# A change to a kernel

A Trainium2 kernel in raw Bass. Each change is traced through the code before it is run; then its result is given, and at the end why.

## The inputs

The reference program's inputs, by name, type and shape:

~~~text
L0_attn_x: float32 [1, 1024, 256]
L0_attn_wq: float32 [256, 256]
L0_attn_wk: float32 [256, 256]
L0_attn_wv: float32 [256, 256]
L0_attn_wo: float32 [256, 256]
L0_ffn_gate_weight: float32 [64, 256]
L0_ffn_w_gate: float32 [64, 256, 96]
L0_ffn_w_up: float32 [64, 256, 96]
L0_ffn_w_down: float32 [64, 96, 256]
~~~

## The kernel

This version passes the check below. Parts that the changes do not touch are left out, as marked.

~~~python
from contextlib import ExitStack
import concourse.bass as bass
from concourse import mybir
F32 = mybir.dt.float32
F32R = mybir.dt.float32r
BF16 = mybir.dt.bfloat16
I32 = mybir.dt.int32
U32 = mybir.dt.uint32
ALU = mybir.AluOpType
ACT = mybir.ActivationFunctionType
AX = mybir.AxisListType
P = 128
N = 1024
D = 256
NT = N // P
DC = D // P
H = 16
DK = D // H
HG = 4
G = H // HG
VW = 32
VC = 20
E = 64
K = 8
I = 96
W_ROW = DC * 2 * I
EXTRA = 32
EXTRA_BITS = 5
CAP = P + EXTRA
EG = 4
NG = E // EG
XR = 272
ID, WEIGHT = D, D + 1
XROWS = N * K + 2 * P
SPILL_UNITS = 2 * P
TURN = 21
SPILL_TURNS = 3
BIG = float(1 << 20)
GBUFS = 4
MASKED = -1.0e30
TAKEN = -3.0e38
EPS = 1e-5
LN_BATCHES = (0, 2, 5, NT)
BOUNDED = "the table is made of experts clamped to E - 1"
B_BANKS, PV_BANK, A_BANKS = (0, 1, 2), 3, (5, 6, 7)
RING, GU_BANKS, X_BANK, EXTRA_BANK = (0, 1, 2), (3, 4, 5), 6, 7
HALF = N // 2
CT = NT // 2
NEG_LAG = 2
LEAD, LEAD_STEPS, LAST_STEPS = 48, 8, 4
WORK = HG * NT * (NT + 1) // 2
PACE = {(0, 0): WORK + 8, (0, 1): WORK + 104, (1, 0): 2 * WORK + 8, (1, 1): 2 * WORK + 72}
STAGE_DMAS = 5
SLOTS = 3
BEFORE_EXPERTS = 2
def a_units(i):
    if i < CT:
        low, width = [], (i + 1) * P
    else:
        low, width = [((j,), 0, HALF, False) for j in range(HG)], (i + 1 - CT) * P
    heads = min(HG, HALF // width)
    return low + [(tuple(range(j, j + heads)), HALF if i >= CT else 0, width, True) for j in range(0, HG, heads)]
def attention_steps():
    return [(c, kt) for c in range(2) for kt in reversed(range((c + 1) * CT))]
STEPS = attention_steps()
NS = len(STEPS)
def span(step):
    c, kt = STEPS[step]
    return c, kt, max(kt * P, c * HALF), (c + 1) * HALF
def attention_order():
    stream = []
    for g in range(G):
        for c in range(2):
            for n, i in enumerate(reversed(range(c * CT, (c + 1) * CT))):
                units = a_units(i)
                for u, (heads, _, width, _) in enumerate(units):
                    stream.append((len(heads) * width // P, [("max", g, i, u)]))
                    if u == NEG_LAG - 1 and n == 0 and (g, c) != (0, 0):
                        stream.append((0, [("neg", g, 0) if c else ("neg", g - 1, 1)]))
    stream.append((0, [("neg", G - 1, 1)]))
    at, taken = {}, [0]
    def fill(key, share):
        here = at[key] = []
        while stream and (taken[0] < share or stream[0][0] == 0):
            work, units = stream.pop(0)
            taken[0] += work
            here += units
        return here
    for step in range(LEAD_STEPS):
        fill((-1, step, 0), LEAD * (step + 1) // LEAD_STEPS)
    done = LEAD
    for g in range(G):
        if g == BEFORE_EXPERTS:
            for m in range(E):
                fill(("experts", m), done + (G * WORK - done) * (m + 2) // E)
        for step, (c, _) in enumerate(STEPS):
            for j in range(HG):
                goal = PACE.get((g, c), G * WORK)
                before = done if c == 0 else PACE.get((g, 0), G * WORK)
                n, of = (step * HG + j, CT * HG) if c == 0 else ((step - CT) * HG + j, NT * HG)
                here = fill((g, step, j), before + (goal - before) * (n + 1) // of)
                if j == 0:
                    here += {(g, 6): [("post", g, 0)], (g, 1): [("post", g - 1, 1)] if g else [],
                             (0, 5): [("table", 0), ("table", 1)],
                             (2, 3): [("attq", 0, 0)], (2, 4): [("outp", 0, 0)], (2, 5): [("outp", 0, 1)],
                             (2, 8): [("attq", 0, 1)], (2, 9): [("outp", 0, 2)], (2, 10): [("outp", 0, 3)],
                             (3, 8): [("attq", 1, 0)], (3, 9): [("outp", 1, 0)], (3, 10): [("outp", 1, 1)],
                             }.get((g, step), [])
        done = PACE.get((g, 1), G * WORK)
    for step, last in enumerate(([], [("post", G - 1, 1)], [("attq", 1, 1)], [("outp", 1, 2), ("outp", 1, 3)])):
        at[(G, step, 0)] = last
    return at
def ring_order():
    order = [("x", 0, 0), ("x", 0, 1)]
    for n in range(NG):
        for p in range(2):
            order += [("x", n + 1, p)] if n + 1 < NG else []
            order += [("y", n, p)]
    return order
def build(nc, x, cos, sin, w_in, w_out, w_gu, w_down, out):
    ctx = ExitStack()
    with ctx:
        def sb(name, shape, dt=F32):
            return ctx.enter_context(nc.sbuf_tensor(name, shape, dt))
        def sem(name):
            return ctx.enter_context(nc.semaphore(name))
        def dram(name, shape, dt=F32):
            return nc.dram_tensor(name, shape, dt).ap()
        WIN = 3 * D + E
        LUMP = 2 * P
        qk_parts = dram("qk_parts", [2 * D, 2, N])
        xd = dram("expert_rows", [XROWS, XR])
        yd = dram("rank_results", [N * K, D])
        x_sb = sb("x_sb", [P, NT, D])
        rows_sb = [sb(f"rows{a}", [P, NT * XR]) for a in range(2)]
        rows, rows_twin = (r[:, :].rearrange("p (t d) -> p t d", d=XR) for r in rows_sb)
        w_out_sb = sb("w_out_sb", [P, DC, D])
        ident = sb("ident", [P, P])
        ones = sb("ones", [P, P])
        ident_b = sb("ident_b", [P, P], BF16)
        ones_b = sb("ones_b", [P, P], BF16)
        zero_b = sb("zero_b", [P, P], BF16)
        before_b = sb("before_b", [P, P], BF16)
        mask_kq = sb("mask_kq", [P, P], BF16)
        fill_b = sb("fill_b", [P, 512], BF16)
        zero = sb("zero", [P, 512])
        part = sb("part", [P, 1])
        stats = sb("stats", [P, NT, 6])
        moments = sb("moments", [P, NT, 2])
        rstd = sb("rstd", [P, NT])
        var_eps = sb("var_eps", [P, NT])
        minus_half = sb("minus_half", [P, NT])
        v_aug = sb("v_aug", [P, NT, H, VC])
        mx = sb("mx", [P, 2, 2, HG, CT])
        mx_low = sb("mx_low", [P, 2, HG, CT])
        neg_hi = sb("neg_hi", [HG * CT, 2, 2, P], F32R)
        neg_lo = sb("neg_lo", [HG * CT, 2, 2, P], F32R)
        att_raw = sb("att_raw", [P, N])
        rec = sb("rec", [P, 4, HG])
        att = sb("att", [P, NT, D])
        routing = sb("routing", [P, 3, NT * E])
        logits, slot_map, weight_map = (routing[:, a, :].rearrange("p (t e) -> p t e", e=E) for a in range(3))
        top_v = sb("top_v", [P, NT, K])
        chosen = sb("chosen", [P, NT, E], BF16)
        top_s = sb("top_s", [P, NT])
        top_r = sb("top_r", [P, NT])
        slot_f = sb("slot_f", [P, NT, K])
        slot_i = sb("slot_i", [P, NT, K], I32)
        expert_at = sb("expert_at", [P, E])
        hi_f = sb("hi_f", [P, NT, K])
        lo_f = sb("lo_f", [P, NT, K])
        at_i = sb("at_i", [P, NT, K], I32)
        at_f = sb("at_f", [P, NT, K])
        meta = sb("meta", [P, NT, K, 2])
        cnt = sb("cnt", [P, E])
        c_end = sb("c_end", [P, E])
        first_row = sb("first_row", [P, E])
        first_i = sb("first_i", [1, E], I32)
        part_i = sb("part_i", [P, 2], I32)
        lane = sb("lane", [P, 2])
        lane_f = sb("lane_f", [P, 1])
        drop = sb("drop", [P, NG, EG + 1])
        drop_spill = sb("drop_spill", [P, SPILL_UNITS // EG])
        drop_now = sb("drop_now", [P, 1])
        dst = sb("dst", [P, 4, EG + 1], I32)
        w_slot = sb("w_slot", [P, 4, EG + 1])
        n_i = sb("n_i", [P, 2, E], I32)
        n_e = sb("n_e", [P, E])
        vectors = sb("vectors", [P, 4, E])
        columns = sb("columns", [P, 4])
        unit_at = sb("unit_at", [P, SPILL_UNITS])
        steps_f = sb("steps_f", [P, SPILL_TURNS])
        steps_i = sb("steps_i", [P, 1], I32)
        att_flat = att[:, :, :].rearrange("p t d -> p (t d)")
        spread = att_flat[:, 0:3 * SPILL_UNITS]
        inside = att_flat[:, 3 * SPILL_UNITS:4 * SPILL_UNITS]
        rest = att_flat[:, 4 * SPILL_UNITS:5 * SPILL_UNITS]
        picked = att_flat[:, 5 * SPILL_UNITS:6 * SPILL_UNITS].rearrange("p (v e) -> p v e", e=E)
        table_e = att_flat[0:1, 6 * SPILL_UNITS:7 * SPILL_UNITS].bitcast(I32)
        table_gi = routing[0:1, :, :].rearrange("p a n -> p (a n)")[:, 0:3 * SPILL_UNITS].bitcast(I32).rearrange("p (u a) -> p u a", a=3)
        y_sum = rows_sb[1][:, 0:D]
        attT_first = rows_sb[0][:, 0:N]
        attT = rows_sb[0][:, N:2 * N]
        front = ExitStack()
        def front_sb(name, shape, dt=F32):
            return front.enter_context(nc.sbuf_tensor(name, shape, dt))
        cos_sb = front_sb("cos_sb", [P, NT, DK])
        sin_sb = front_sb("sin_sb", [P, NT, DK])
        w_in_sb = front_sb("w_in_sb", [P, DC, WIN])
        xnT = front_sb("xnT", [P, DC, N])
        rope_c = front_sb("rope_c", [P, 2, 2 * D])
        rope_s = front_sb("rope_s", [P, 2, 2 * D])
        qk_rot = front_sb("qk_rot", [P, 2, 2 * D])
        front.close()
        probs = sb("probs", [P, 4, HG, HALF])
        probs_flat = probs[:, :, :, :].rearrange("p b h n -> p (b h n)")
        g_first = sb("gate_up_first", [P, EG * W_ROW])
        at = [EG * W_ROW, EG * D, (EG + 1) * XR]
        wgu = [g_first[:, :], probs_flat[:, 0:at[0]]]
        wdn = [rows_sb[0][:, 0:EG * D], probs_flat[:, at[0]:at[0] + at[1]]]
        xe = [rows_sb[1][:, 0:(EG + 1) * XR], probs_flat[:, at[0] + at[1]:sum(at)]]
        xe = [b.rearrange("p (e d) -> p e d", d=XR) for b in xe]
        key_at, key_hi, key_lo, key_rest = (att_flat[:, a * NT * E:(a + 1) * NT * E].rearrange("p (t e) -> p t e", e=E)
                                            for a in range(4))
        slot0 = [sb("qz0", [P, 2, HG, HALF], F32R), sb("kz0", [P, 2, HG, HALF], F32R)]
        second = ExitStack()
        slot1 = [second.enter_context(nc.sbuf_tensor(name, [P, 2, HG, HALF], F32R)) for name in ("qz1", "kz1")]
        second.close()
        work = sb("work", [P, 2 * 2 * HG * HALF])
        xT_size, y_size = EG * DC * CAP, EG * D
        xT = [work[:, b * xT_size:(b + 1) * xT_size].rearrange("p (e c n) -> p e c n", e=EG, c=DC) for b in range(2)]
        y_at = 2 * xT_size
        y_sb = [work[:, y_at + b * y_size:y_at + (b + 1) * y_size] for b in range(2)]
        yx_at = y_at + 2 * y_size
        yx_sb = [work[:, yx_at + b * D:yx_at + (b + 1) * D] for b in range(2)]
        h_at = yx_at + 2 * D
        def hidden_part(n):
            return work[0:I, h_at + n * CAP:h_at + (n + 1) * CAP]
# ... lines 239 to 243 left out
        part_hi = third.enter_context(nc.sbuf_tensor("part_hi", [P, 2, 4, LUMP], F32R))
        part_lo = third.enter_context(nc.sbuf_tensor("part_lo", [P, 2, 4, LUMP], F32R))
# ... lines 246 to 249 left out
        ps = ctx.enter_context(nc.psum_tensor("ps", [P, 8, 512], F32))
# ... lines 251 to 324 left out
        s_ysc = [sem(f"results_scattered{b}") for b in range(2)]
        s_sX = sem("spill_transposed")
        s_sXe = sem("spill_xT_ready")
        s_sgu = sem("spill_gate_up")
        s_sth = sem("spill_tanh")
        s_ssg = sem("spill_silu")
        s_sh = sem("spill_hidden")
        s_sdn = sem("spill_down")
        s_sye = sem("spill_result")
        s_ssc = sem("spill_results_scattered")
        s_sbeg = sem("spill_scatter_begun")
        s_all = sem("all_results_scattered")
        s_sdst = sem("spill_addressed")
        s_g = [sem(f"results_gathered{b}") for b in range(GBUFS)]
        s_sum = sem("ranks_summed")
        s_comb = sem("token_tile_combined")
        s_out = sem("stored")
        CONSTS = 12
        SPILL_LOADS = 16 * 3 * EG
        CLEARS = (4, 4, 2)
        a_at = attention_order()
        a_order = [unit for units in a_at.values() for unit in units]
        a_no = {unit: n for n, unit in enumerate(a_order)}
        places = list(a_at)
        a_before = sum(len(a_at[key]) for key in places[:places.index(("experts", 0))])
        a_after = a_before + sum(len(a_at[("experts", m)]) for m in range(E))
        neg_order = [unit[1:] for unit in a_order if unit[0] == "neg"]
        negs_before = sum(unit[0] == "neg" for unit in a_order[:a_before])
        negs_of = [[unit[1:] for m in range(n * EG, (n + 1) * EG) for unit in a_at[("experts", m)] if unit[0] == "neg"]
                   for n in range(NG)]
        bank_of = [X_BANK if a_before <= n < a_after else A_BANKS[n % len(A_BANKS)] for n in range(len(a_order))]
        ring = ring_order()
        ring_no = {turn: n for n, turn in enumerate(ring)}
        def a_bank(unit):
            return ps[:, bank_of[a_no[unit]], :]
        def b_no(g, step, j):
            return (g * NS + step) * HG + j
        def head_rows(tile, g, j, tile_no, rows_):
            c, t = divmod(tile_no, CT)
            return tile[g % SLOTS][0:rows_, c, j, t * P:(t + 1) * P]
        def ring_bank(kind, n, p):
            return ps[:, RING[ring_no[(kind, n, p)] % len(RING)], :]
        def wait_ring(eng, kind, n, p):
            turn = ring_no[(kind, n, p)] - len(RING)
            if turn >= 0:
                was, m, q = ring[turn]
                eng.wait_ge(s_Xe[q], m + 1) if was == "x" else eng.wait_ge(s_ye, 2 * m + q + 1)
        def gate_up_bank(m):
            return ps[0:I, GU_BANKS[m % len(GU_BANKS)], :]
        def token_half(tile, c, row=64):
            return tile[row:P, c, :, :].rearrange("p h n -> p (h n)")
        def loop_groups(eng, more, body):
            with eng.Fori(1, SPILL_TURNS + 1) as turn:
                with eng.If(turn <= more):
                    with eng.Fori(0, TURN) as u:
                        body(turn * TURN + u + (1 - TURN))
        def load_more(eng):
            return eng.value_load(steps_i[0:1, 0:1], min_val=0, max_val=SPILL_TURNS)
        block = ctx.enter_context(nc.Block())
        @block.sync
        def _(sp):
            xv = x.rearrange("(t p) d -> t p d", p=P)
            w_in_rows = w_in.rearrange("(c p) n -> p c n", p=P)
            for t in range(NT):
                sp.dma_start(x_sb[:, t, :], xv[t]).then_inc(s_x[t], 16)
                if t == 1:
                    sp.dma_start(w_in_sb[:, :, 0:2 * D], w_in_rows[:, :, 0:2 * D]).then_inc(s_wqk, 16)
                    sp.dma_start(w_in_sb[:, :, 2 * D:WIN], w_in_rows[:, :, 2 * D:WIN]).then_inc(s_wload, 16)
            sp.dma_start(w_out_sb[:, :, :], w_out.rearrange("(c p) n -> p c n", p=P)).then_inc(s_wload, 16)
            def store_parts(m):
                for w, (tile, ready) in enumerate(((part_hi, s_hi), (part_lo, s_lo))):
                    sp.wait_ge(ready, 2 * m + 2)
                    sp.dma_start(qk_parts[:, w, :].rearrange("(b p) n -> p b n", p=P)[:, :, m * LUMP:(m + 1) * LUMP],
                                 tile[:, m % 2, :, :].bitcast(F32)).then_inc(s_parts[m % 2], 16)
            def stage(g, c):
                n = slice(c * HALF, (c + 1) * HALF)
                f = D + g * HG * DK
                sp.wait_ge(s_clear[g % SLOTS], CLEARS[g % SLOTS])
                parts = qk_parts[f:f + HG * DK, :, n]
                for r, step, src in ((0, 1, parts), (32, 2, parts[:, 1:2]), (33, 2, parts[:, 0:1])):
                    sp.dma_start(kz[g % SLOTS][r:r // 32 * 32 + 32:step, c, :, :].bitcast(F32),
                                 src.rearrange("(j f) w n -> (f w) j n", j=HG)).then_inc(s_staged[g % SLOTS][c], 16)
                f = g * HG * DK
                for r in (0, 32):
                    sp.dma_start(qz[g % SLOTS][r:r + 2 * DK, c, :, :].bitcast(F32),
                                 qk_parts[f:f + HG * DK, :, n].rearrange("(j f) w n -> (f w) j n", j=HG),
                                 ).then_inc(s_staged[g % SLOTS][c], 16)
            def place_negmax(g, c):
                sp.wait_ge(s_neg, neg_order.index((g, c)) + 1)
                for r, src in ((96, neg_hi), (97, neg_lo)):
                    sp.dma_start(qz[g % SLOTS][r:r + 1, c, :, :].bitcast(F32).rearrange("o h (i q) -> o (h i) q", q=P),
                                 src[:, g % 2, c, :].bitcast(F32)).then_inc(s_negd[g % SLOTS][c], 16)
            for m in range(NT // 2):
                store_parts(m)
                if m == 1:
                    for b in range(2):
                        sp.wait_ge(s_parts[b], 32)
                    stage(0, 0)
            for b in range(2):
                sp.wait_ge(s_parts[b], 64)
            stage(0, 1)
            stage(1, 0)
            stage(1, 1)
            def load_gate_up(n):
                sp.dma_start(wgu[n % 2], w_gu[n].rearrange("p e w -> p (e w)")).then_inc(s_wg[n % 2], 16)
            def load_down(n):
                sp.dma_start(wdn[n % 2][0:I, :], w_down[n].rearrange("i e d -> i (e d)")).then_inc(s_wd[n % 2], 16)
            def registers(table, top):
                _, v = nc.values_load_multi_w_load_instructions(
                    table, engines=[mybir.EngineType.SP], min_val=0, max_val=top,
                    skip_runtime_bounds_check_because=BOUNDED)
                return v
            def load_rows(n):
                b = n % 2
                at = registers(first_i[0:1, n * EG:(n + 1) * EG], N * K)
                for e in range(EG):
                    sp.dma_start(xe[b][:, e, :], xd[bass.ds(at[e], P), :]).then_inc(s_xm[b], 16)
                for e in range(EG):
                    sp.dma_start(xe[b][e * EXTRA:(e + 1) * EXTRA, EG, :],
                                 xd[bass.ds(at[e] + P, EXTRA), :]).then_inc(s_xx[b], 16)
            def stage_last():
                sp.wait_ge(s_bp, b_no(0, NS - 1, HG - 1) + 1)
                stage(3, 0)
                stage(3, 1)
            place_negmax(*neg_order[0])
            load_gate_up(0)
            place_negmax(*neg_order[1])
            stage(2, 0)
            stage(2, 1)
            for g, c in neg_order[2:negs_before]:
                place_negmax(g, c)
            stage_last()
            for a in range(2):
                sp.wait_ge(s_scat[a], 16 * NT * K // 2)
            sp.wait_ge(s_first, 1)
            sp.wait_ge(s_filled, 16)
            load_rows(0)
            load_down(0)
            sp.wait_ge(s_pv, BEFORE_EXPERTS * NS)
            load_rows(1)
            load_gate_up(1)
            load_down(1)
            def load_spill(s):
                v = registers(table_gi[0:1, bass.ds(s * EG, EG), :], N * K)
                for e in range(EG):
                    n, i = (nc.s_assert_within(v[3 * e + a], 0, top, skip_runtime_bounds_check_because=BOUNDED)
                            for a, top in ((0, NG - 1), (1, EG - 1)))
                    sp.dma_start(wgu[0][:, e * W_ROW:(e + 1) * W_ROW],
                                 w_gu[bass.ds(n, 1), :, bass.ds(i, 1), :].rearrange("a p b w -> (a p) (b w)"),
                                 ).then_inc(s_spill, 16)
                    sp.dma_start(wdn[0][0:I, e * D:(e + 1) * D],
                                 w_down[bass.ds(n, 1), :, bass.ds(i, 1), :].rearrange("a p b w -> (a p) (b w)"),
                                 ).then_inc(s_spill, 16)
                    sp.dma_start(xe[0][e * EXTRA:(e + 1) * EXTRA, EG, :],
                                 xd[bass.ds(v[3 * e + 2], EXTRA), :]).then_inc(s_spill, 16)
            for n in range(NG):
                sp.wait_ge(s_gu, EG * (n + 1))
                if n + 2 < NG:
                    load_gate_up(n + 2)
                if n == 0:
                    sp.wait_ge(s_X, 2)
                    sp.wait_ge(s_Xx, 1)
                    sp.wait_ge(s_dst, 2)
                    load_rows(2)
                if n + 1 < NG:
                    sp.wait_ge(s_X, 2 * n + 4)
                    sp.wait_ge(s_Xx, n + 2)
                    sp.wait_ge(s_dst, 2 * n + 4)
                if n + 3 < NG:
                    load_rows(n + 3)
                sp.wait_ge(s_dn, 2 * n + 2)
                sp.wait_ge(s_dnx, n + 1)
                if n + 2 < NG:
                    load_down(n + 2)
                if n == NG - 2:
                    sp.wait_ge(s_table, 2)
                    load_spill(0)
                for g, c in negs_of[n]:
                    place_negmax(g, c)
            more = load_more(sp)
            def spill_group(s):
                sp.wait_ge(s_ssc, s * 16)
                sp.dma_start(drop_now[:, 0:1], drop_spill[:, bass.ds(s, 1)]).then_inc(s_spill, 16)
                load_spill(s)
            loop_groups(sp, more, spill_group)
            for b in range(2):
                sp.wait_ge(s_ysc[b], 16 * (EG + 1) * NG // 2)
            sp.wait_ge(s_ssc, more * (16 * TURN) + 16)
            sp.sem_inc(s_all, 1)
            for t in range(NT):
                sp.wait_ge(s_res, NT // 2 + t // 2 + 1)
                sp.wait_ge(s_comb, t + 1)
                sp.dma_start(out.rearrange("(t p) d -> t p d", p=P)[t], x_sb[:, t, :]).then_inc(s_out, 16)
            sp.wait_ge(s_out, 16 * NT)
        @block.gpsimd
        def _(pool):
            chained = [0]
            def link(ins):
                chained[0] += 1
                ins.then_inc(s_pchain, 1)
                pool.wait_ge(s_pchain, chained[0])
            pool.memset(zero[:, :], 0.0).then_inc(s_zero, 1)
            link(pool.memset(ident[:, :], 0.0))
            pool.affine_select(out=ident[:, :], in_=ident[:, :], compare_op=ALU.not_equal, fill=1.0, base=0,
                               pattern=[[-1, P]], channel_multiplier=1).then_inc(s_ident, 1)
            link(pool.memset(minus_half[:, :], -0.5))
            def spare_keys(b, w):
                pool.memset(token_half(kz[b], w, 0).bitcast(F32), 1.0).then_inc(s_clear[b], 1)
            def spare_queries(b, w):
                pool.memset(token_half(qz[b], w, 0).bitcast(F32), 0.0).then_inc(s_clear[b], 1)
            spare_keys(0, 0)
            for n, (lo, hi) in enumerate(zip(LN_BATCHES, LN_BATCHES[1:])):
                pool.wait_ge(s_var, hi)
                pool.tensor_tensor(rstd[:, lo:hi], var_eps[:, lo:hi], minus_half[:, lo:hi], ALU.pow).then_inc(s_rstd, 1)
                if n == 0:
                    spare_keys(0, 1)
                    pool.memset(ones[:, :], 1.0).then_inc(s_ones, 1)
            def constants(n):
                if n == 0:
                    link(pool.memset(ident_b[:, :], 0.0))
                    pool.affine_select(out=ident_b[:, :], in_=ident_b[:, :], compare_op=ALU.not_equal, fill=1.0, base=0,
                                       pattern=[[-1, P]], channel_multiplier=1).then_inc(s_const, 1)
                    pool.memset(ones_b[:, :], 1.0).then_inc(s_const, 1)
                    pool.memset(zero_b[:, :], 0.0).then_inc(s_const, 1)
                if n == 1:
                    link(pool.memset(before_b[:, :], 1.0))
                    pool.affine_select(out=before_b[:, :], in_=before_b[:, :], compare_op=ALU.is_gt, fill=0.0, base=0,
                                       pattern=[[1, P]], channel_multiplier=-1).then_inc(s_const, 1)
                if n == 2:
                    link(pool.memset(mask_kq[:, :], 0.0))
                    pool.affine_select(out=mask_kq[:, :], in_=mask_kq[:, :], compare_op=ALU.is_ge, fill=MASKED, base=0,
                                       pattern=[[1, P]], channel_multiplier=-1).then_inc(s_const, 1)
                if n == 3:
                    pool.memset(fill_b[:, :], 0.0).then_inc(s_const, 1)
                if n == 4:
                    pool.iota(part[:, :], [[0, 1]], base=0, channel_multiplier=1,
                              allow_small_or_imprecise_dtypes=True).then_inc(s_const, 1)
                    pool.iota(part_i[:, 0:1], [[0, 1]], base=0, channel_multiplier=1).then_inc(s_const, 1)
                    pool.iota(expert_at[:, :], [[4, E]], base=4, channel_multiplier=0,
                              allow_small_or_imprecise_dtypes=True).then_inc(s_const, 1)
                    pool.iota(unit_at[:, :], [[EXTRA, SPILL_UNITS]], base=0, channel_multiplier=0,
                              allow_small_or_imprecise_dtypes=True).then_inc(s_const, 1)
                    pool.iota(meta[:, :, :, 0], [[P * K, NT], [1, K]], base=0, channel_multiplier=K,
                              allow_small_or_imprecise_dtypes=True).then_inc(s_const, 1)
                if n == 6:
                    for copy in (rows, rows_twin):
                        pool.memset(copy[:, :, D:XR], 0.0).then_inc(s_pad, 1)
                if n == 5 and VC > DK + 1:
                    link(pool.memset(v_aug[:, :, :, DK + 1:VC], 0.0))
                if n == 5:
                    pool.memset(v_aug[:, :, :, DK:DK + 1], 1.0).then_inc(s_const, 1)
            for t in range(NT):
                pool.wait_ge(s_rope, 3 * (t + 1))
                if t >= 2:
                    pool.wait_ge(s_qkT, t - 1)
                pool.tensor_tensor(qk_rot[:, t % 2, :], rope_c[:, t % 2, :], rope_s[:, t % 2, :],
                                   ALU.add).then_inc(s_rot, 1)
                constants(t)
            for w in range(2):
                spare_keys(1, w)
                spare_queries(1, w)
            by_expert_at = expert_at[:, :].rearrange("p (a e) -> p a e", a=1).to_broadcast([P, NT, E])
# ... lines 587 to 608 left out
            def scatter(source, at, signal):
                pool.indirect_dma_start(yd[:, :], bass.IndirectOffsetOnAxis(ap=at, axis=0), source, None,
                                        bounds_check=N * K - 1, oob_is_err=False).then_inc(signal, 16)
# ... lines 612 to 620 left out
            def spill_group(s):
                pool.wait_ge(s_sye, s + 1)
                pool.sem_inc(s_sbeg, 1)
                scatter(yx_sb[0], dst[:, 0, EG:EG + 1], s_ssc)
# ... lines 625 to 636 left out
        def _(act):
# ... lines 638 to 640 left out
            def zeros(lo, hi, n):
                return zero[lo:hi, :].rearrange("p (a n) -> p a n", a=1).to_broadcast([hi - lo, n, 512])
            act.dma_start(xd[N * K:XROWS, :].rearrange("(a p) d -> p a d", p=P),
                          zero[:, 0:XR].rearrange("p (a n) -> p a n", a=1).to_broadcast([P, 2, XR])).then_inc(s_filled, 16)
            def spare_queries(b, w):
                act.activation(token_half(qz[b], w).rearrange("p (a n) -> p a n", n=512), zeros(64, P, HG),
                               ACT.Copy).then_inc(s_clear[b], 1)
            spare_queries(0, 0)
            spare_queries(0, 1)
            def xT_out(t):
                act.wait_ge(s_xT, t + 1)
                act.activation(xnT[:, :, t * P:(t + 1) * P],
                               ps[:, t % 2, 0:DC * P].rearrange("p (c n) -> p c n", n=P), ACT.Copy).then_inc(s_xTe, 1)
            def v_out(t):
                act.wait_ge(s_projv, t + 1)
                bank = ps[:, 4 + t % 2, :]
                act.activation(logits[:, t, :], bank[:, D:D + E], ACT.Copy)
                act.activation(v_aug[:, t, :, 0:DK], bank[:, 0:D].rearrange("p (h c) -> p h c", c=DK),
                               ACT.Copy).then_inc(s_vlog, 1)
            def hi_out(t):
                m = t // 2
                act.wait_ge(s_qkT, t + 1)
                if m >= 2:
                    act.wait_ge(s_parts[m % 2], 32 * (m // 2))
                act.activation(part_hi[:, m % 2, :, t % 2 * P:(t % 2 + 1) * P],
                               ps[:, 6 + t % 2, :].rearrange("p (b n) -> p b n", n=P), ACT.Copy).then_inc(s_hi, 1)
# ... lines 667 to 683 left out
            def exps(g, step, j):
                _, _, lo, hi = span(step)
                turn = g * NS + step
                if turn >= 4:
                    act.wait_ge(s_pv, turn - 3)
                n = b_no(g, step, j)
                act.wait_ge(s_bp, n + 1)
                here = slice(lo % HALF, (hi - 1) % HALF + 1)
                act.activation(probs[:, turn % 4, j, here], ps[:, B_BANKS[n % len(B_BANKS)], here],
                               ACT.Exp, scale=DK ** -0.5).then_inc(s_be, 1)
            def att_out(g, c):
                act.wait_ge(s_pv, g * NS + (CT if c == 0 else NS))
                if g >= 1:
                    act.wait_ge(s_ap, a_no[("post", g - 1, c)] + 1)
                act.activation(att_raw[:, c * HALF:(c + 1) * HALF], ps[:, PV_BANK + c, :], ACT.Copy).then_inc(s_acc, 1)
            def tanh(m):
                act.wait_ge(s_gu, m + 1)
                act.activation(th[m % 3], gate_up_bank(m)[:, 0:CAP], ACT.Tanh, scale=0.5).then_inc(s_th, 1)
            def xT_pair(n):
                act.wait_ge(s_X, n * 2 + 1)
                if n >= 2:
                    act.wait_ge(s_gu, EG * (n - 1))
                act.activation(xT[n % 2][:, 0:2, :, 0:P],
                               ring_bank("x", n, 0).rearrange("p (e c n) -> p e c n", e=2, c=DC),
                               ACT.Copy).then_inc(s_Xe[0], 1)
# ... lines 709 to 721 left out
            def spare_result(n):
                act.wait_ge(s_dnx, n + 1)
                act.activation(yx_sb[n % 2], ps[:, EXTRA_BANK, D:2 * D], ACT.Copy,
                               scale=w_slot[:, n % 4, EG:EG + 1]).then_inc(s_yxe, 1)
# ... lines 726 to 751 left out
            for g in range(G):
                if g == BEFORE_EXPERTS:
                    att_out(g - 1, 1)
                    experts()
                for step in range(NS):
                    for j in range(HG):
                        exps(g, step, j)
                    if step == CT:
                        att_out(g, 0)
                    if g > 0 and step == 0 and g != BEFORE_EXPERTS:
                        att_out(g - 1, 1)
            att_out(G - 1, 1)
        @block.tensor
        def _(pe):
            def x_transpose(t):
                pe.wait_ge(s_xn, t + 1)
                if t >= 2:
                    pe.wait_ge(s_xTe, t - 1)
                for c in range(DC):
                    last = pe.transpose(ps[:, t % 2, c * P:(c + 1) * P], rows[:, t, c * P:(c + 1) * P], ident[:, :])
                last.then_inc(s_xT, 1)
            def project(t):
                pe.wait_ge(s_xTe, t + 1)
                if t >= 2:
                    pe.wait_ge(s_rope, 3 * (t - 1))
                for c in range(DC):
                    last = pe.matmul(ps[:, 2 + t % 2, 0:2 * D], xnT[:, c, t * P:(t + 1) * P],
                                     w_in_sb[:, c, 0:2 * D], start=(c == 0), stop=(c == DC - 1))
                last.then_inc(s_proj, 1)
            def project_v(t):
                if t >= 2:
                    pe.wait_ge(s_vlog, t - 1)
                for c in range(DC):
                    last = pe.matmul(ps[:, 4 + t % 2, 0:WIN - 2 * D], xnT[:, c, t * P:(t + 1) * P],
                                     w_in_sb[:, c, 2 * D:WIN], start=(c == 0), stop=(c == DC - 1))
                last.then_inc(s_projv, 1)
            def qk_transpose(t):
                pe.wait_ge(s_rot, t + 1)
                if t >= 2:
                    pe.wait_ge(s_lo, t - 1)
                for b in range(4):
                    last = pe.transpose(ps[:, 6 + t % 2, b * P:(b + 1) * P], qk_rot[:, t % 2, b * P:(b + 1) * P],
                                        ident[:, :])
                last.then_inc(s_qkT, 1)
# ... lines 796 to 809 left out
            def counts():
                pe.wait_ge(s_chosen, 1)
                for t in range(NT):
                    pe.matmul(ps[:, 3, 0:E], ones_b[:, :], chosen[:, t, :], start=(t == 0), stop=(t == NT - 1))
                for t in range(NT):
                    for s in range(t + 1):
                        last = pe.matmul(ps[:, 4, t * E:(t + 1) * E], before_b[:, :] if s == t else ones_b[:, :],
                                         chosen[:, s, :], start=(s == 0), stop=(s == t))
                last.then_inc(s_cnt, 1)
            counts()
            pe.wait_ge(s_lo, NT)
            def a_free(unit):
                n = a_no[unit]
                same_bank = [m for m in range(n) if bank_of[m] == bank_of[n]]
                if same_bank:
                    pe.wait_ge(s_ad, same_bank[-1] + 1)
                return a_bank(unit)
# ... lines 827 to 841 left out
            def neg_transpose(g, c):
                bank = a_free(("neg", g, c))
                if c == 1:
                    pe.wait_ge(s_mx, g + 1)
                else:
                    pe.wait_ge(s_ad, a_no[("max", g, 0, 0)] + 1)
                pe.transpose(bank[0:HG * CT, 0:P], mx[:, g % 2, c, :, :].rearrange("p h i -> p (h i)"),
                             ident[:, :]).then_inc(s_ap, 1)
# ... lines 850 to 875 left out
            def post(g, q):
                bank = a_free(("post", g, q))
                pe.wait_ge(s_acc, 2 * g + q + 1)
                for t in range(4):
                    last = pe.transpose(bank[:, t * P:(t + 1) * P], att_raw[:, (4 * q + t) * P:(4 * q + t + 1) * P],
                                        ident[:, :])
                last.then_inc(s_ap, 1)
            def spread_columns(q):
                bank = a_free(("table", q))
                pe.wait_ge(s_ones, 1)
                pe.wait_ge(s_spread, 1)
                lo, hi = ((0, 2 * SPILL_UNITS), (2 * SPILL_UNITS, 3 * SPILL_UNITS))[q]
                pe.matmul(bank[:, 0:hi - lo], ones[:, :], spread[:, lo:hi], start=True, stop=True).then_inc(s_ap, 1)
            def att_transposes(h, q):
                bank = a_free(("attq", h, q))
                pe.wait_ge(s_att, 2 * (2 * h + 1) + q + 1)
                for t in range(CT):
                    last = pe.transpose(bank[:, t * P:(t + 1) * P], att[:, q * CT + t, h * P:(h + 1) * P], ident[:, :])
                last.then_inc(s_ap, 1)
            def out_pair(h, m):
                bank = a_free(("outp", h, m))
                pe.wait_ge(s_ad, a_no[("attq", h, m // 2)] + 1)
                for t in (2 * m, 2 * m + 1):
                    last = pe.matmul(bank[:, t % 2 * D:(t % 2 + 1) * D], (attT_first, attT)[h][:, t * P:(t + 1) * P],
                                     w_out_sb[:, h, :], start=True, stop=True)
                last.then_inc(s_ap, 1)
# ... lines 902 to 911 left out
            def transpose_spare(n):
                pe.wait_ge(s_xx[n % 2], 16 * EG * (n // 2 + 1))
                if n >= 2:
                    pe.wait_ge(s_yxe, n - 1)
                for c in range(DC):
                    last = pe.transpose(ps[:, EXTRA_BANK, c * P:(c + 1) * P],
                                        xe[n % 2][:, EG, c * P:(c + 1) * P], ident[:, :])
                last.then_inc(s_Xx, 1)
# ... lines 920 to 936 left out
            def down(n, p):
                pe.wait_ge(s_h, n * EG + 2 * p + 2)
                wait_ring(pe, "y", n, p)
                bank = ring_bank("y", n, p)
                for e in range(2):
                    last = pe.matmul(bank[:, e * D:(e + 1) * D], hh[2 * p + e][:, 0:P],
                                     wdn[n % 2][0:I, (2 * p + e) * D:(2 * p + e + 1) * D], start=True, stop=True)
                last.then_inc(s_dn, 1)
            def spare_down(n):
                pe.wait_ge(s_Xxe, min(n + 2, NG))
                for e in range(EG):
                    last = pe.matmul(ps[EXTRA * e:EXTRA * (e + 1), EXTRA_BANK, D:2 * D], hh[e][:, P:CAP],
                                     wdn[n % 2][0:I, e * D:(e + 1) * D], start=True, stop=True, skip_group_check=True)
                last.then_inc(s_dnx, 1)
# ... lines 951 to 976 left out
            def experts():
# ... lines 978 to 980 left out
                transpose_spare(0)
                pe.wait_ge(s_acc, 2 * BEFORE_EXPERTS)
                for n in range(NG):
                    for m in range(n * EG, (n + 1) * EG):
# ... lines 985 to 1002 left out
            make = {"max": max_scores, "neg": neg_transpose, "post": post, "table": spread_columns,
                    "attq": att_transposes, "outp": out_pair}
            pv_turns = [(g, step) for g in range(G) for step in range(NS)]
            for g, step, j in (key for key in places if key[0] != "experts"):
                if (g, step, j) == (BEFORE_EXPERTS, 0, 0):
                    pv(g - 1, NS - 1)
                    experts()
# ... lines 1010 to 1015 left out
                for kind, *what in a_at[(g, step, j)]:
                    make[kind](*what)
                if 0 <= g < G and j == 1 and (g, step) not in ((0, 0), (BEFORE_EXPERTS, 0)):
                    pv(*pv_turns[g * NS + step - 1])
                if (g, step) == (G, 0):
                    pv(G - 1, NS - 1)
        @block.vector
        def _(dve):
            chained = [0]
            def link(ins):
                chained[0] += 1
                ins.then_inc(s_vchain, 1)
                dve.wait_ge(s_vchain, chained[0])
            def measure(t):
                dve.wait_ge(s_x[t], 16)
                link(dve.bn_stats(stats[:, t, :], x_sb[:, t, :]))
                link(dve.bn_aggr(moments[:, t, :], stats[:, t, :]))
                dve.tensor_scalar(var_eps[:, t:t + 1], moments[:, t, 1:2], EPS, None, ALU.add).then_inc(s_var, 1)
            def normalise(t):
                dve.wait_ge(s_rstd, sum(t >= border for border in LN_BATCHES))
                dve.tensor_scalar(rows[:, t, 0:D], x_sb[:, t, :], moments[:, t, 0:1], rstd[:, t:t + 1],
                                  ALU.subtract, ALU.mult).then_inc(s_xn, 1)
# ... lines 1038 to 1043 left out
                def table(tab):
                    return tab[:, t, :].rearrange("p (a c) -> p a c", a=1).to_broadcast([P, heads, DK])
# ... lines 1046 to 1050 left out
            def lo_out(t):
                m = t // 2
                dve.wait_ge(s_hi, t + 1)
                if m >= 2:
                    dve.wait_ge(s_parts[m % 2], 32 * (m // 2))
                here = slice(t % 2 * P, (t % 2 + 1) * P)
                dve.tensor_tensor(part_lo[:, m % 2, :, here], ps[:, 6 + t % 2, :].rearrange("p (b n) -> p b n", n=P),
                                  part_hi[:, m % 2, :, here].bitcast(F32), ALU.subtract).then_inc(s_lo, 1)
            def top(t):
                dve.wait_ge(s_vlog, t + 1)
                dve.max(top_v[:, t, :], logits[:, t, :]).then_inc(s_top, 1)
            def replace(t):
                dve.wait_ge(s_top, t + 1)
                dve.match_replace(slot_map[:, t, :], top_v[:, t, :], logits[:, t, :], TAKEN).then_inc(s_rep, 1)
# ... lines 1065 to 1084 left out
            def by_expert(vector):
                return vector[:, :].rearrange("p (a e) -> p a e", a=1).to_broadcast([P, NT, E])
# ... lines 1087 to 1157 left out
            def spill_units():
                link(dve.tensor_tensor(picked, vectors[:, :, :], ident[:, 0:E].rearrange("p (a e) -> p a e", a=1)
                                       .to_broadcast([P, 4, E]), ALU.mult))
                link(dve.tensor_reduce(columns[:, :], picked, AX.X, ALU.add))
                link(dve.tensor_scalar(rest, unit_at[:, :], columns[:, 1:2], None, ALU.is_ge))
                link(dve.scalar_tensor_tensor(inside, unit_at[:, :], columns[:, 0:1], rest, ALU.is_ge, ALU.subtract))
                for a, column in enumerate((part[:, 0:1], columns[:, 2:3], columns[:, 3:4])):
                    last = dve.tensor_scalar(spread[:, a * SPILL_UNITS:(a + 1) * SPILL_UNITS], inside, column, None, ALU.mult)
                last.then_inc(s_spread, 1)
# ... lines 1167 to 1179 left out
                        r = slice(e * EXTRA, (e + 1) * EXTRA)
                        link(dve.tensor_scalar(drop_spill[r, :], rest[r, e::EG], lane[r, 0:1], BIG, ALU.is_le, ALU.mult))
                    link(dve.tensor_copy(drop_now[:, :], drop_spill[:, 0:1]))
                    dve.sem_inc(s_table, 1)
                dve.wait_ge(s_table, q + 1)
                dve.sem_inc(s_ad, 1)
            def use_max(g, i, u):
                unit = ("max", g, i, u)
                heads, _, width, diagonal = a_units(i)[u]
                bank = a_bank(unit)[:, 0:len(heads) * width].rearrange("p (h n) -> p h n", n=width)
                here = slice(heads[0], heads[-1] + 1)
                dve.wait_ge(s_ap, a_no[unit] + 1)
                best = mx[:, g % 2, i // CT, here, i % CT] if diagonal else mx_low[:, g % 2, here, i % CT]
                dve.tensor_reduce(best, bank, AX.X, ALU.max).then_inc(s_ad, 1)
                if i == CT and u == len(a_units(i)) - 1:
                    dve.wait_ge(s_ad, a_no[unit] + 1)
                    dve.tensor_tensor(mx[:, g % 2, 1, :, :], mx[:, g % 2, 1, :, :], mx_low[:, g % 2, :, :],
                                      ALU.max).then_inc(s_mx, 1)
            def use_neg(g, c):
                unit = ("neg", g, c)
                dve.wait_ge(s_ap, a_no[unit] + 1)
                bank = a_bank(unit)[0:HG * CT, 0:P]
                link(dve.tensor_scalar(neg_hi[:, g % 2, c, :], bank, -1.0, None, ALU.mult))
                dve.scalar_tensor_tensor(neg_lo[:, g % 2, c, :], bank, -1.0, neg_hi[:, g % 2, c, :].bitcast(F32),
                                         ALU.mult, ALU.subtract).then_inc(s_neg, 1)
                dve.wait_ge(s_neg, neg_order.index((g, c)) + 1)
                dve.sem_inc(s_ad, 1)
            def use_post(g, q):
                unit = ("post", g, q)
                dve.wait_ge(s_ap, a_no[unit] + 1)
                bank = a_bank(unit).rearrange("p (t h c) -> p t h c", h=HG, c=VW)
                link(dve.reciprocal(rec[:, :, :].rearrange("p t (h a) -> p t h a", a=1), bank[:, :, :, DK:DK + 1]))
                dve.tensor_tensor(
                    att[:, 4 * q:4 * q + 4, g * HG * DK:(g + 1) * HG * DK].rearrange("p t (h c) -> p t h c", c=DK),
                    bank[:, :, :, 0:DK],
                    rec[:, :, :].rearrange("p t (h a) -> p t h a", a=1).to_broadcast([P, 4, HG, DK]),
                    ALU.mult).then_inc(s_att, 1)
                dve.wait_ge(s_att, 2 * g + q + 1)
                dve.sem_inc(s_ad, 1)
            def use_attq(h, q):
                unit = ("attq", h, q)
                if (h, q) == (0, 0):
                    dve.wait_ge(s_scat[0], 16 * NT * K // 2)
                dve.wait_ge(s_ap, a_no[unit] + 1)
                dve.tensor_copy((attT_first, attT)[h][:, q * HALF:(q + 1) * HALF], a_bank(unit)).then_inc(s_ad, 1)
            def use_outp(h, m):
                unit = ("outp", h, m)
                dve.wait_ge(s_ap, a_no[unit] + 1)
                two = x_sb[:, 2 * m:2 * m + 2, :].rearrange("p t d -> p (t d)")
                dve.tensor_tensor(two, a_bank(unit), two, ALU.add).then_inc(s_res, 1)
                residuals[0] += 1
                dve.wait_ge(s_res, residuals[0])
                dve.sem_inc(s_ad, 1)
            residuals = [0]
            def hidden(m):
                dve.wait_ge(s_th, m + 1)
                if m >= EG:
                    dve.wait_ge(s_dn, 2 * (m // EG - 1) + m % EG // 2 + 1)
                    dve.wait_ge(s_dnx, m // EG)
                bank = gate_up_bank(m)
                dve.scalar_tensor_tensor(sg[m % 2], th[m % 3], 1.0, bank[:, 0:CAP], ALU.add, ALU.mult).then_inc(s_sg, 1)
                dve.wait_ge(s_sg, m + 1)
                dve.tensor_tensor(hh[m % EG], sg[m % 2], bank[:, CAP:2 * CAP], ALU.mult).then_inc(s_h, 1)
            def xT_pair(n):
                dve.wait_ge(s_X, n * 2 + 2)
                if n >= 2:
                    dve.wait_ge(s_gu, EG * (n - 1))
                dve.tensor_copy(xT[n % 2][:, 2:4, :, 0:P], ring_bank("x", n, 1)
                                .rearrange("p (e c n) -> p e c n", e=2, c=DC)).then_inc(s_Xe[1], 1)
            def xT_spare(n):
                dve.wait_ge(s_Xx, n + 1)
                if n >= 2:
                    dve.wait_ge(s_gu, EG * (n - 1))
                dve.tensor_copy(xT[n % 2][:, :, :, P:CAP].rearrange("p e c n -> p c e n"),
                                ps[:, EXTRA_BANK, 0:D].rearrange("p (c e n) -> p c e n", c=DC, e=EG)).then_inc(s_Xxe, 1)
            def address(n):
                if n == 0:
                    dve.wait_ge(s_drop, EG + 1)
                dve.wait_ge(s_xm[n % 2], 16 * EG * (n // 2 + 1))
                dve.wait_ge(s_xx[n % 2], 16 * EG * (n // 2 + 1))
                if n >= 4:
                    dve.wait_ge(s_ysc[n % 2], 16 * (EG + 1) * (n // 2 - 1))
                dve.tensor_tensor(dst[:, n % 4, :], xe[n % 2][:, :, ID], drop[:, n, :], ALU.add).then_inc(s_dst, 1)
                dve.tensor_copy(w_slot[:, n % 4, :], xe[n % 2][:, :, WEIGHT]).then_inc(s_dst, 1)
            def spill_group(s):
                dve.wait_ge(s_sX, s + 1)
                dve.tensor_copy(xT[0][:, :, :, P:CAP].rearrange("p e c n -> p c e n"),
                                ps[:, EXTRA_BANK, 0:D].rearrange("p (c e n) -> p c e n", c=DC, e=EG)).then_inc(s_sXe, 1)
                if isinstance(s, int):
                    dve.wait_ge(s_spill, SPILL_LOADS)
                    dve.wait_ge(s_ysc[0], 16 * (EG + 1) * NG // 2)
                else:
                    dve.wait_ge(s_spill, s * (SPILL_LOADS + 16) + SPILL_LOADS)
                    dve.wait_ge(s_ssc, s * 16)
                dve.tensor_tensor(dst[:, 0, EG:EG + 1], xe[0][:, EG, ID:ID + 1], drop_now[:, :], ALU.add).then_inc(s_sdst, 1)
                dve.tensor_copy(w_slot[:, 0, EG:EG + 1], xe[0][:, EG, WEIGHT:WEIGHT + 1]).then_inc(s_sdst, 1)
                dve.wait_ge(s_sth, s + 1)
                bank = ps[0:I, GU_BANKS[0], 0:2 * EG * EXTRA].rearrange("p (e w n) -> p e w n", e=EG, w=2)
                if isinstance(s, int):
                    dve.wait_ge(s_dnx, NG)
                dve.scalar_tensor_tensor(spill_sg, spill_th, 1.0, bank[:, :, 0, :], ALU.add, ALU.mult).then_inc(s_ssg, 1)
                dve.wait_ge(s_ssg, s + 1)
                dve.tensor_tensor(spill_h, spill_sg, bank[:, :, 1, :], ALU.mult).then_inc(s_sh, 1)
            def experts():
                address(0)
                xT_pair(0)
                xT_spare(0)
                for n in range(NG):
                    for m in range(n * EG, (n + 1) * EG):
                        hidden(m)
                        for kind, *what in a_at[("experts", m)]:
                            use[kind](*what)
                    if n + 1 < NG:
                        address(n + 1)
                        xT_spare(n + 1)
                        xT_pair(n + 1)
                spill_group(0)
                dve.wait_ge(s_table, 2)
                more = load_more(dve)
                loop_groups(dve, more, spill_group)
            def combine(t):
                dve.wait_ge(s_g[t % GBUFS], 16 * (t // GBUFS + 1))
                ranks = gathered[t % GBUFS]
                for half in (K // 2, K // 4):
                    link(dve.tensor_tensor(ranks[:, 0:half, :], ranks[:, 0:half, :], ranks[:, half:2 * half, :], ALU.add))
                dve.tensor_tensor(y_sum, ranks[:, 0, :], ranks[:, 1, :], ALU.add).then_inc(s_sum, 1)
                dve.wait_ge(s_sum, t + 1)
                dve.tensor_tensor(x_sb[:, t, :], x_sb[:, t, :], y_sum, ALU.add).then_inc(s_comb, 1)
                dve.wait_ge(s_comb, t + 1)
            prepare = {(0, 2): drops, (0, 3): spill_counts, (0, 4): spill_units}
            combine_at = {(2, 7): 0, (2, 9): 1, (2, 11): 2, (3, 2): 3, (3, 4): 4, (3, 6): 5, (3, 8): 6, (3, 10): 7}
            use = {"attq": use_attq, "outp": use_outp, "table": tables, "max": use_max, "neg": use_neg, "post": use_post}
            for g, step, j in (key for key in places if key[0] != "experts"):
                if (g, step, j) == (BEFORE_EXPERTS, 0, 0):
                    experts()
                for kind, *what in a_at[(g, step, j)]:
                    use[kind](*what)
                if j == HG - 1 and (g, step) in prepare:
                    prepare[(g, step)]()
                if j == HG - 1 and (g, step) in combine_at:
                    combine(combine_at[(g, step)])
def kernel(**inputs):
    import numpy as np
    import concourse.bacc as bacc
    from concourse.bass_utils import run_bass_kernel_spmd
    f32 = np.float32
    inv = (f32(10000.0) ** (-(np.arange(0, DK, 2, dtype=f32) / f32(DK)))).astype(f32)
    ang = (np.arange(N, dtype=f32)[:, None] * inv).astype(f32)
    cos = np.repeat(np.cos(ang), 2, axis=1).astype(f32)
    sin = np.repeat(np.sin(ang), 2, axis=1).astype(f32) * np.tile(np.array([-1, 1], f32), DK // 2)
    def by_tile(a):
        return np.ascontiguousarray(a.reshape(NT, P, DK).transpose(1, 0, 2))
    a = {k: np.asarray(v) for k, v in inputs.items()}
    w_in = np.concatenate([a["L0_attn_wq"].T, a["L0_attn_wk"].T, a["L0_attn_wv"].T, a["L0_ffn_gate_weight"].T], 1)
    gu = np.concatenate([a["L0_ffn_w_gate"], a["L0_ffn_w_up"]], 2)
    gu = gu.reshape(NG, EG, DC, P, 2 * I).transpose(0, 3, 1, 2, 4).reshape(NG, P, EG, DC * 2 * I)
    down = a["L0_ffn_w_down"].reshape(NG, EG, I, D).transpose(0, 2, 1, 3)
    arrays = {
        "x": a["L0_attn_x"].reshape(N, D), "cos": by_tile(cos), "sin": by_tile(sin), "w_in": w_in,
        "w_out": a["L0_attn_wo"].T, "w_gu": gu, "w_down": down,
    }
    arrays = {k: np.ascontiguousarray(v) for k, v in arrays.items()}
    nc = bacc.Bacc("TRN2", target_bir_lowering=False, num_devices=1)
    args = [nc.dram_tensor(k, v.shape, mybir.dt.from_np(v.dtype), kind="ExternalInput").ap() for k, v in arrays.items()]
    out = nc.dram_tensor("out", (N, D), F32, kind="ExternalOutput").ap()
    build(nc, *args, out)
    r = run_bass_kernel_spmd(nc, [arrays], core_ids=[0])
    return r.results[0]["out"].reshape(1, N, D)
~~~

## The check

Each version is built for the chip and then run in the instruction-level simulator with its race detector on. The run must end, and the outputs must be finite and agree with the reference within bounds. A version can fail by a data race, a semaphore race, a deadlock, NaN or inf, wrong values, a read of memory that it has not written, or a refusal by the build. The simulator fills memory that was never written with NaN and refuses most reads of bytes that still belong to an earlier tile.

## Change 1, to the kernel above

~~~diff
--- before.py
+++ after.py
@@ -49,10 +49,11 @@
 NEG_LAG = 2
 LEAD, LEAD_STEPS, LAST_STEPS = 48, 8, 4
 WORK = HG * NT * (NT + 1) // 2
-PACE = {(0, 0): WORK + 8, (0, 1): WORK + 104, (1, 0): 2 * WORK + 8, (1, 1): 2 * WORK + 72}
+PACE = {(0, 0): WORK + 8, (0, 1): WORK + 104, (1, 0): 2 * WORK + 8, (1, 1): 2 * WORK + 104, (2, 0): 3 * WORK + 8,
+        (2, 1): 3 * WORK + 56}
 STAGE_DMAS = 5
 SLOTS = 3
-BEFORE_EXPERTS = 2
+BEFORE_EXPERTS = 3
 def a_units(i):
     if i < CT:
         low, width = [], (i + 1) * P
@@ -102,8 +103,8 @@
                 if j == 0:
                     here += {(g, 6): [("post", g, 0)], (g, 1): [("post", g - 1, 1)] if g else [],
                              (0, 5): [("table", 0), ("table", 1)],
-                             (2, 3): [("attq", 0, 0)], (2, 4): [("outp", 0, 0)], (2, 5): [("outp", 0, 1)],
-                             (2, 8): [("attq", 0, 1)], (2, 9): [("outp", 0, 2)], (2, 10): [("outp", 0, 3)],
+                             (3, 2): [("attq", 0, 0)], (3, 3): [("outp", 0, 0)], (3, 4): [("outp", 0, 1), ("attq", 0, 1)],
+                             (3, 5): [("outp", 0, 2)], (3, 7): [("outp", 0, 3)],
                              (3, 8): [("attq", 1, 0)], (3, 9): [("outp", 1, 0)], (3, 10): [("outp", 1, 1)],
                              }.get((g, step), [])
         done = PACE.get((g, 1), G * WORK)
@@ -452,8 +453,9 @@
             stage(2, 0)
             stage(2, 1)
             for g, c in neg_order[2:negs_before]:
+                if (g, c) == (2, 0):
+                    stage_last()
                 place_negmax(g, c)
-            stage_last()
             for a in range(2):
                 sp.wait_ge(s_scat[a], 16 * NT * K // 2)
             sp.wait_ge(s_first, 1)
@@ -1307,7 +1309,7 @@
                 dve.tensor_tensor(x_sb[:, t, :], x_sb[:, t, :], y_sum, ALU.add).then_inc(s_comb, 1)
                 dve.wait_ge(s_comb, t + 1)
             prepare = {(0, 2): drops, (0, 3): spill_counts, (0, 4): spill_units}
-            combine_at = {(2, 7): 0, (2, 9): 1, (2, 11): 2, (3, 2): 3, (3, 4): 4, (3, 6): 5, (3, 8): 6, (3, 10): 7}
+            combine_at = {(3, 4): 0, (3, 5): 1, (3, 6): 2, (3, 7): 3, (3, 8): 4, (3, 9): 5, (3, 10): 6, (3, 11): 7}
             use = {"attq": use_attq, "outp": use_outp, "table": tables, "max": use_max, "neg": use_neg, "post": use_post}
             for g, step, j in (key for key in places if key[0] != "experts"):
                 if (g, step, j) == (BEFORE_EXPERTS, 0, 0):
~~~

### Trace

1. The diff, hunk by hunk.
- `PACE` gains (2,0) and (2,1), and (1,1) rises; `BEFORE_EXPERTS` goes from 2 to 3. This moves A units, their banks and the expert phase.
- `attq`/`outp` of half 0 move from group 2 to group 3: `rows_sb[0]`, `x_sb`, `s_ad`, `s_res`.
- `stage_last()` now runs before `place_negmax(2, 0)`: slot 0 of `qz`/`kz`, `s_staged[0]`.
- `combine_at` moves to (3,4)..(3,11): `gathered`, `y_sum`, `x_sb`, `s_comb`.

2. The A stream. `WORK` = 4·8·9/2 = 144. Each group has 40 for c=0 and 104 for c=1. `neg(g,0)` follows the second unit of c=1, at 144g+48. `neg(g,1)` follows the second unit of the next group, at 144(g+1)+8.
- Goals: (1,0) 296, (1,1) 392, (2,0) 440, (2,1) 488.
- `neg(2,0)` falls at 336, before group 2. `neg(2,1)` falls at 440, by the end of (2,0), and `fill` also takes zero-work entries. `neg(3,0)` falls at 480, before the experts.
- The remaining 88 units are spread by `(G * WORK - done) * (m + 2) // E`. At m=62 this is 88, so `neg(3,1)` lands in expert block n=15, and `negs_of[15]` places it.
Every negative maximum is produced before its scores.

3. Can SP deadlock? `neg_order` is (0,0),(0,1),(1,0),(1,1),(2,0),(2,1),(3,0),(3,1), and `negs_before` = 7. `neg(2,1)` follows two group-3 max units, which need group 3 in slot 0. If `stage_last` had stayed after the loop, SP would wait for `neg(2,1)` while PE waited for staging. The third hunk issues it earlier. Its wait, `s_bp >= b_no(0, NS - 1, HG - 1) + 1`, needs only group 0's scores, whose inputs are the first two placements. No cycle. `place_negmax(3, 0)` then precedes `load_rows(0)`; `neg(3,0)` is issued before `experts()` on both PE and DVE, so SP reaches the row loads.

4. Does slot 0 get overwritten while group 0 still reads it? Group 0's max units end at 144, below the (0,0) goal of 152, so PE issues them before the last group-0 score. Matmuls complete in program order, as the Trainium skill says of the tensor engine, so the `s_bp` wait covers both kinds of read. Group 0's waits on `s_staged[0]` and `s_negd[0]` also precede that score, so group 3's increments come later.

5. Does `work` collide with a live slot? `slot1` is two tensors of 2·4·512 = 4096 elements, then closed; `work` has 8192 in their place. The groups use slots 0, 1, 2, 0. At the experts only group 3 remains, in slot 0; group 1's scores are over. `probs` is free too: SP waits `s_pv >= BEFORE_EXPERTS * NS` = 36 before `load_rows(1)` and `load_gate_up(1)`.

6. Double buffers `mx` and `neg_hi[:, g % 2, c]`. `use_neg(3,0)` rewrites the bytes that `place_negmax(1,0)` reads by DMA. DVE has no direct wait on `s_negd`. Group 1's scores consume the placed rows before PE reaches `neg(3,0)` at 480, in the (2,1) pass. DVE waits `s_ap` for that transpose. The line that waits on `s_negd` is left out, but group 2 against group 0 has the same relation. `mx[1]` is rewritten by max units of group 3 from 432 on, after `neg(1,1)` at 296. DVE's `s_ap` wait orders it.

7. ACT and PV at the new border. `att_out(1,1)` now runs at (2,0), and `att_out(2,1)` runs before `experts()`, waiting for `post(1,1)`, now at (2,1): already issued. PE calls `pv(1,11)` at (2,0,1), skips (3,0,1), and calls `pv(2,11)` before `experts()`. `s_acc` reaches 2·3 = 6, exactly what PE waits for before banks 3 and 4 become gate-up banks. The count holds.

8. Banks after the experts. Units per group: 11 + 27 = 38 max and 2 neg, so 160 for four groups. Two tables and the posts (0,0), (0,1), (1,0), (1,1), (2,0) make 167 by the end of the experts. So `post(2,1)` is n=167, 167 % 3 = 2, bank 7, the `EXTRA_BANK`. Formerly `post(1,1)` was n=165, in bank 5. For `post(2,1)`, `a_free` waits only for an old A unit in bank 7, not for the spill's result read there by ACT.

9. Is that read ordered? `post(2,1)` stands at (3,1). Group 3's first score is b_no 144; score 147 reuses bank 0 and needs `s_be` for exponential 144, since three banks rotate. ACT issues that exponential after its whole `experts()`, spill loop included, and the Trainium skill gives ScalarE's queue as strict FIFO. PE issues score 147 in step (3,0), before (3,1). The bank wait itself is in the left-out `scores`; the rotation requires one. DVE's spill reads in bank 7 raise `s_sXe`, which the spill's gate-up needs. The suspicion closes on the exponential order.

10. Entry side: `transpose_spare(0)` writes bank 7, and the drain of earlier A units there lies in left-out lines 978 to 980. `a_before` is computed, so no printed constant goes stale.

11. The moved outputs. `attq(0,0)` at (3,2) needs `s_att` 3 and `attq(0,1)` needs 4; groups 0 and 1 supply both. `outp(0,0)` at (3,3) and `outp(0,1)` at (3,4) read half 0; `attq(0,1)` follows in (3,4) and writes the other half. `outp(0,2)` and `outp(0,3)` follow at (3,5) and (3,7). `attq(1,0)` at (3,8) needs `s_att` 7, that is `post(3,0)` at (3,6). `attT_first` overlays `wdn[0]`, but all its reads on PE, the spill's included, precede these transposes.

12. Combines 0 to 7 run in order on DVE. `use_outp` waits `s_res` and `combine` waits `s_comb`, so the updates of `x_sb` never overlap. The store of tile t waits `s_res >= 4 + t//2 + 1`, the half-1 `outp` of that tile, and `s_comb >= t + 1`. The pending `outp(1,2)` and `outp(1,3)` at (4,3) raise `s_res` to 8 before tiles 4 to 7 leave. The gather code is left out; its printed dependence, `s_all`, needs nothing after the experts.

13. Weighing: every moved constant agrees with the new border, and the one reordered SP call removes the cycle that the new pace would create. The riskiest access is `post(2,1)` in bank 7, closed by the ACT exponentials that follow `experts()`. Left-out bank drains carry the remaining risk. The version is expected to pass.

Verdict before the run: it passes the check (chance of passing: 82 in 100).

### Result

The version passed the check. It also gave the right result on a Trainium2 chip.

## Why change 1 passed

A near version deadlocked:

~~~text
DeadlockException: Deadlock detected!
simulate(): machine quiescent with 10 timeline(s) still parked — deadlock:
  Core 0: PE waits for SP, SP waits for DVE, DVE waits for PE.
  The program has branches, so an instruction said to be still to come may never run.
  Core 0: PE is stuck at I-4313 (EventSemaphore, just before kernel.py:836): heads_staged00 (Sem136) is 80 and must be >= 160. SP I-143 (DMACopy, kernel.py:406) would add 16, but comes 5 instructions after I-136, where SP is stuck; 4 more instructions would add to it.
[cut]
~~~

From that version to this one:

~~~diff
--- before.py
+++ after.py
@@ -454,6 +454,7 @@
             stage(2, 1)
             for g, c in neg_order[2:negs_before]:
+                if (g, c) == (2, 0):
+                    stage_last()
                 place_negmax(g, c)
-            stage_last()
             for a in range(2):
                 sp.wait_ge(s_scat[a], 16 * NT * K // 2)
~~~

The riskiest point is SP's issue order. With `BEFORE_EXPERTS = 3`, `negs_before` grows to 7, so `for g, c in neg_order[2:negs_before]:` now includes (2,1) and (3,0). `neg(2,1)` comes at 144·3 + 8 = 440 units of work, after two max units of group 3. Those read slot 0 (3 % `SLOTS`), which `stage_last()` refills. `if (g, c) == (2, 0): stage_last()` issues that refill before SP can wait for `neg(2,1)`. Its own wait, `s_bp` for group 0's last score, needs nothing later.

The near version issued `stage_last()` after the loop. Its message shows PE held at `heads_staged00`, 80 of 160: one stage of 5 DMAs at 16 each had landed, and group 3's needs a second. SP I-143, which would add 16, stands after I-136, where SP is stuck waiting for DVE, and DVE waits for PE. The SP wait is likely `s_neg` in `place_negmax(2, 1)`; the message does not name it. Before the change the late `stage_last()` was safe because `negs_before` was 5: (2,1) was placed among the experts.

The deciding rule comes from the code and the message: an in-order issuer must not wait for a result that needs a DMA it issues later.

The trace in hindsight. Step 3 decided it: it names the cycle the late `stage_last` would make, and the near version's message shows that cycle.

Step 2 is loose, though its figures hold, in "At m=62 this is 88, so `neg(3,1)` lands in expert block n=15": work 572 is reached at m=57 (share 569) and the last unit, of 4, is taken at m=60 (share 573), so the entry falls at m=60. Block n=15 is still right.

Step 6 (the wait on `s_negd`), step 9 (the wait on `s_be` and the order of scores) and step 10 (lines 978 to 980) rested on left-out lines. Step 12's `s_all` dependence is a guess, since only its increment is printed. Step 12 is also wrong that `s_res` reaches 8 before tiles 4 to 7 leave: tiles 4 and 5 wait for 7 only, tiles 6 and 7 for 8. The passing run reported no race in these places.

To carry over. When a phase border or pace moves so that more items fall into a loop of blocking waits on one queue, check whether any waited-for item needs a DMA that the same queue issues only after the loop.
